# A change to a kernel

A Trainium2 kernel in raw Bass. Each change is traced through the code before it is run; then its result is given, and at the end why.

## The inputs

From the reference program:

~~~python
kernel_name = 'mk_decoder_preln_d4_seqx_r8_a053f0'
~~~

The reference program's inputs, by name, type and shape:

~~~text
x: float32 [8, 256, 128]
ctx_768: float32 [8, 256, 96]
L0_attn_Wq: float32 [128, 128]
L0_attn_Wk: float32 [128, 128]
L0_attn_Wv: float32 [128, 128]
L0_attn_rel_table: float32 [255, 16]
L0_attn_gamma: float32 [128]
L0_attn_beta: float32 [128]
L0_xattn_Wq: float32 [128, 1024]
L0_xattn_Wk: float32 [96, 1024]
L0_xattn_Wv: float32 [96, 1024]
L0_xattn_Wo: float32 [1024, 128]
L0_xattn_bo: float32 [128]
L0_ffn_gate_w: float32 [8, 128]
L0_ffn_gate_b: float32 [8]
L0_ffn_w1: float32 [8, 128, 512]
L0_ffn_b1: float32 [8, 512]
L0_ffn_w2: float32 [8, 512, 128]
L0_ffn_b2: float32 [8, 128]
L1_attn_w: float32 [128, 512]
L1_attn_u: float32 [128, 512]
L1_attn_bias: float32 [512]
L1_xattn_Wq: float32 [128, 512]
L1_xattn_Wk: float32 [96, 512]
L1_xattn_Wv: float32 [96, 512]
L1_xattn_Wout: float32 [512, 128]
L1_xattn_bout: float32 [128]
L1_ffn_gate_w: float32 [8, 128]
L1_ffn_w1: float32 [8, 128, 128]
L1_ffn_b1: float32 [8, 128]
L1_ffn_w2: float32 [8, 128, 128]
L1_ffn_b2: float32 [8, 128]
L1_ffn_w3: float32 [8, 128, 128]
L1_ffn_b3: float32 [8, 128]
L1_ffn_sw1: float32 [256, 128]
L1_ffn_sw2: float32 [256, 128]
L1_ffn_sw3: float32 [128, 256]
L2_attn_Wq: float32 [128, 128]
L2_attn_Wk: float32 [128, 128]
L2_attn_Wv: float32 [128, 128]
L2_attn_Wo: float32 [128, 128]
L2_attn_bo: float32 [128]
L2_xattn_Wq: float32 [128, 128]
L2_xattn_bq: float32 [128]
L2_xattn_Wk: float32 [96, 128]
L2_xattn_bk: float32 [128]
L2_xattn_Wv: float32 [96, 128]
L2_xattn_bv: float32 [128]
L2_xattn_Wo: float32 [128, 128]
L2_xattn_bo: float32 [128]
L2_ffn_router_w: float32 [16, 128]
L2_ffn_bias: float32 [16]
L2_ffn_gate_w: float32 [16, 128, 128]
L2_ffn_up_w: float32 [16, 128, 128]
L2_ffn_down_w: float32 [16, 128, 128]
L2_ffn_sh_gate_w: float32 [128, 256]
L2_ffn_sh_up_w: float32 [128, 256]
L2_ffn_sh_down_w: float32 [256, 128]
L3_attn_Wq: float32 [128, 128]
L3_attn_bq: float32 [128]
L3_attn_Wk: float32 [128, 128]
L3_attn_bk: float32 [128]
L3_attn_Wv: float32 [128, 128]
L3_attn_bv: float32 [128]
L3_attn_Wp: float32 [128, 128]
L3_attn_bp: float32 [128]
L3_xattn_w_q: float32 [128, 1024]
L3_xattn_w_k: float32 [96, 1024]
L3_xattn_w_v: float32 [96, 1024]
L3_xattn_w_o: float32 [1024, 128]
L3_xattn_b_o: float32 [128]
L3_ffn_gate_W: float32 [8, 128]
L3_ffn_W_gate: float32 [8, 512, 128]
L3_ffn_W_up: float32 [8, 512, 128]
L3_ffn_W_down: float32 [8, 128, 512]
~~~

## The kernel

This version passes the check below. Parts that the changes do not touch are left out, as marked.

~~~python
from contextlib import ExitStack
import numpy as np
import concourse.bass as bass
from concourse import mybir
F32 = mybir.dt.float32
BF16 = mybir.dt.bfloat16
F16 = mybir.dt.float16
ALU = mybir.AluOpType
ACT = mybir.ActivationFunctionType
AX = mybir.AxisListType
P = 128
B, S, D, CD = 8, 256, 128, 96
T = S // P
NT = B * T
TOK = B * S
# ... lines 16 to 30 left out
FFN = {
    "L0f": dict(chunks=[4] * 8, glu=False, ahead=1),
    "L2f": dict(chunks=[1] * 16 + [2], glu=True, ahead=2),
    "L3f": dict(chunks=[4] * 8, glu=True, ahead=1),
}
LAYERS = ["L0a", "L0x", "L0f", "L1a", "L1x", "L1f", "L2a", "L2x", "L2f", "L3a", "L3x", "L3f"]
HALO = 32
PADS = S + 2 * HALO
ROWS = {}
_at = 0
for _n, _w in [("L0x_bo", 128), ("L1x_bo", 128), ("L2a_bo", 128), ("L2x_bv", 128), ("L2x_bo", 128),
               ("L3a_bqkv", 384), ("L3a_bp", 128), ("L3x_bo", 128), ("L0f_b2", 1024), ("L1f_b2", 1024)]:
    ROWS[_n] = _at
    _at += _w
ROWS_W = _at
WIDE = {}
_at = 0
for _n, _w in [("gamma", 128), ("beta", 128), ("L0f_gb", 8), ("L2f_bias", 16), ("L1f_b3", 1024)]:
    WIDE[_n] = (_at, _w)
    _at += _w
# ... lines 51 to 57 stand in the diff
WEIGHTS = {}
def _place(layer, region, parts):
    at = 0
    for name, cols, rows in parts:
# ... lines 62 to 76 left out
GATES = {"L0f": (0, 8), "L1f": (8, 8), "L2f": (16, 16), "L3f": (32, 8)}
REGION_W = {"wL0a": 384, "wL1a": 1024, "wL2a": 512, "wL2x": 512, "wL3a": 512, "wL1x": 2048,
# ... lines 79 to 83 left out
BIAS_CHUNKS = 8
HALVES = 8
LAG = 1
I32, U32 = mybir.dt.int32, mybir.dt.uint32
# ... lines 88 to 93 stand in the diff
        if item[0] == "tail" and layer == LAYERS[-1]:
# ... lines 95 to 98 left out
    for layer in LAYERS:
        if layer in ATT:
# ... lines 101 to 134 left out
        elif layer in FFN:
            put(layer, -2, ("gate",))
            E = len(FFN[layer]["chunks"])
# ... lines 138 to 155 left out
    for layer in ["init"] + LAYERS:
# ... lines 157 to 166 left out
def build(nc, d, out):
    sched, order, bank_of, behind = side_schedule()
    last_block = LAYERS[-1]
# ... lines 170 to 175 left out
    for l in LAYERS:
        if l in ATT and ATT[l]["dh"] == 64:
            pair0[l] = n_pair
            n_pair += B * ATT[l]["H"] // 2
# ... lines 180 to 186 stand in the diff
            n_exp += B * len(FFN[l]["chunks"])
# ... lines 188 to 193 left out
        moved[k] = n_moved
# ... lines 195 to 201 stand in the diff
    PER_VAR = 2 if last_block == "L0a" else 1
# ... lines 203 to 213 left out
    with ExitStack() as ctx:
        def sb(name, shape, dt=F32):
            return ctx.enter_context(nc.sbuf_tensor(name, shape, dt))
        def sem(name):
            return ctx.enter_context(nc.semaphore(name))
        psS = [ctx.enter_context(nc.psum_tensor(f"psS{i}", [P, 512], F32)) for i in range(2)]
        psT = [ctx.enter_context(nc.psum_tensor(f"psT{i}", [P, 512], F32)) for i in range(2)]
        psO = [ctx.enter_context(nc.psum_tensor(f"psO{i}", [P, 512], F32)) for i in range(2)]
        psM = [ctx.enter_context(nc.psum_tensor(f"psM{i}", [P, 512], F32)) for i in range(2)]
# ... lines 223 to 226 left out
        qz = sb("qz", [P, 4096])
        kv = sb("kv", [P, 4096])
        prob = sb("prob", [P, 4, 512])
        probT = sb("probT", [P, 2, 512])
        o_sb = sb("o_sb", [P, 2, 512])
        oT = sb("oT", [P, 2048])
# ... lines 233 to 235 left out
        W = {r: sb(r, [P, w]) for r, w in REGION_W.items()}
        gw = sb("gw", [P, 40])
        bias_parts = sb("bias_parts", [P, ROWS_W], BF16)
        bias_raw = W["wA"][:, REGION_W["wA"] - 4096:REGION_W["wA"] - 4096 + ROWS_W]
        wide = sb("wide", [P, WIDE_W])
        cols = sb("cols", [P, COLS_W])
        ident = sb("ident", [P, P])
        ones = sb("ones", [P, P])
        onesb = sb("onesb", [P, P], BF16)
# ... lines 245 to 265 left out
        xn = sb("xn", [P, T, D])
        lg = sb("lg", [P, NT, 16])
        wexp = sb("wexp", [P, NT, 16])
# ... lines 269 to 281 left out
        la, sk_d, sk_e = (prob[:, 0, 128 * i:128 * i + 128].rearrange("p (n e) -> p n e", e=8) for i in range(3))
        sk_s, sk_l, sk_m = (prob[:, 1, 32 * i:32 * i + 32] for i in range(3))
        sk_col, sk_diag = prob[:, 1, 128:256], prob[:, 1, 256:264]
# ... lines 285 to 299 stand in the diff
        held, row_f, empty = cut(1664, 80), cut(1744, 40), cut(1784, 40)
        row_to, row_from = cut(1824, 40).bitcast(I32), cut(1864, 40).bitcast(I32)
        place_hot = oT[:, :].bitcast(BF16).rearrange("p (j n) -> p j n", n=P)
        tile_hot = kv[:, 2304:3584].bitcast(BF16).rearrange("p (j n) -> p j n", n=80)
        got = kv[:, 0:128 * ROOM].rearrange("p (i d) -> p i d", d=D)
        gotT = kv[:, 1024:1280].rearrange("p (i n) -> p i n", i=2)
        y_sb = kv[:, 1280:1792].rearrange("p (i d) -> p i d", i=4)
# ... lines 307 to 313 stand in the diff
        def k_pair(g):
# ... lines 315 to 339 left out
        def rel_bias(r, kt):
# ... lines 341 to 347 stand in the diff
        s_bias_zero = sem("s_bias_zero")
        s_bias_split = sem("s_bias_split")
# ... lines 350 to 382 left out
        s_xn = sem("s_xn")
# ... lines 384 to 407 left out
        s_routing_exp = sem("s_routing_exp")
        s_routing_in = sem("s_routing_in")
# ... lines 410 to 423 left out
        s_plan = sem("s_plan")
        s_xn_kept = sem("s_xn_kept")
        s_rt_dve = sem("s_rt_dve")
        s_rt_pe = sem("s_rt_pe")
        s_got = [sem(f"s_got{i}") for i in range(ROOM)]
        s_sent = [sem(f"s_sent{i}") for i in range(4)]
        s_tile_x = sem("s_tile_x")
        s_tile_xT = sem("s_tile_xT")
        s_tile_up = sem("s_tile_up")
        s_tile_silu = sem("s_tile_silu")
        s_tile_mid = sem("s_tile_mid")
        s_tile_turn = sem("s_tile_turn")
        s_tile_midT = sem("s_tile_midT")
        s_tile_down = sem("s_tile_down")
        s_tile_y = sem("s_tile_y")
        s_back = [sem(f"s_back{b}") for b in range(B)]
        s_final = sem("s_final")
# ... lines 441 to 444 left out
        def xT(layer):
            return xTs[:, LAYERS.index(layer) % 2, :]
# ... lines 447 to 449 left out
        def all_done(eng, layer):
            eng.wait_ge(s_side_done, moved[(before(layer), ("tail", B - 1))])
# ... lines 452 to 455 left out
        def _(sp):
# ... lines 457 to 462 left out
            for l in LAYERS:
# ... lines 464 to 469 left out
                if l == "L0a":
                    sp.dma_start(wide[:, :], d["wide"].broadcast_to([P, WIDE_W])).then_inc(s_load["vec"], 16)
                    sp.dma_start(cols[:, :], d["cols"]).then_inc(s_load["vec"], 16)
                    sp.dma_start(gw[:, :], d["gw"]).then_inc(s_load["gw"], 16)
                    sp.wait_ge(s_rel_ext, 32)
                    src = d["rel_ext"]
                    windows = bass.AP(tensor=src.tensor, offset=0, ap=[[16, P], [16 * P, 4], [1, 256]])
                    sp.dma_start(rel_rows, windows).then_inc(s_load["rel"], 16)
                    sp.dma_start(ctxT[:, :], d["ctxT"]).then_inc(s_load["ctx"], 16)
# ... lines 479 to 506 stand in the diff
        def _(pool):
            g = g_ = nc.gpsimd
            step = [0]
            def link(ins):
                step[0] += 1
                ins.then_inc(s_const, 1)
                pool.wait_ge(s_const, step[0])
# ... lines 514 to 541 left out
            def inverse_root():
                n = powers[0]
                powers[0] += 1
                pool.wait_ge(s_var, n + 1)
                g.tensor_tensor(rstd[:, :], ve[:, :], mhalf[:, :], ALU.pow).then_inc(s_rstd, 1)
# ... lines 547 to 589 left out
            def share_out(layer):
# ... lines 591 to 595 left out
                for s in range(-1, B * J + 9):
# ... lines 597 to 606 left out
                    if layer == "L0x" and 0 <= s < 5 * BIAS_CHUNKS - 5:
# ... lines 608 to 619 stand in the diff
                    g.memset(eights.rearrange("p (a i) -> p a i", i=8)[:, :, i:i + 1], float(8 ** i))
# ... lines 621 to 645 stand in the diff
            for b in range(B):
                inverse_root()
            for layer in LAYERS:
                if layer in ATT:
                    a = ATT[layer]
                    pool.wait_ge(s_load[layer], n_loads(layer))
# ... lines 652 to 682 left out
                elif layer == "L1f":
                    for b in range(B):
                        for e in range(8):
# ... lines 686 to 689 left out
                            g.tensor_tensor(x[:, T * b:T * b + T, :], x[:, T * b:T * b + T, :],
# ... lines 691 to 703 stand in the diff
            copy = lambda dst, src: a_.activation(dst, src, ACT.Copy)
            side = [0]
            def move(layer, item):
# ... lines 707 to 769 left out
                elif kind == "gate":
                    E = GATES[layer][1]
                    ins = copy(lg[:, :, 0:E], m[:, 0:NT * E].rearrange("p (n e) -> p n e", n=NT))
                ins.then_inc(s_side_done, 1)
            def moves(layer, step, late=None):
                for item in sched.get((layer, step), ()):
                    if late is None or late == (item[0] in LATE):
                        move(layer, item)
# ... lines 778 to 835 left out
            def experts(layer):
                f = FFN[layer]
                E = len(f["chunks"])
# ... lines 839 to 841 left out
                for n in range(-ahead, NE + 4):
                    if n + ahead < NE:
# ... lines 844 to 853 left out
                        else:
# ... lines 855 to 858 left out
                            for c in range(0, C, 2):
# ... lines 860 to 864 left out
                                ins.then_inc(s_hop, 1)
# ... lines 866 to 888 stand in the diff
                if layer in ATT:
                    attention(layer)
                elif layer in FFN:
                    moves(layer, -2)
                    if layer != "L3f":
                        if layer == "L2f":
# ... lines 895 to 902 stand in the diff
                            act.wait_ge(s_sk_in, k + 1)
                            if k % 2 == 0:
                                a_.activation(sk_e[:, :, :], sk_d[:, :, :], ACT.Exp).then_inc(s_sk_act, 1)
                            elif k == 1:
                                a_.activation(sk_l[:, 0:16], sk_s[:, 0:16], ACT.Ln).then_inc(s_sk_act, 1)
                            else:
                                a_.activation(sk_l[:, 0:8], psO[1][:, 0:8], ACT.Ln).then_inc(s_sk_act, 1)
                        for r in range(len(SINK_RUNS) + 1):
                            act.wait_ge(s_sk_in, 5 + 2 * r)
                            a_.activation(sk_e[:, :, :], la[:, :, :], ACT.Exp).then_inc(s_sk_act, 1)
# ... lines 913 to 919 stand in the diff
                    moves(layer, -2)
                    act.wait_ge(s_routing_in, rout_no[layer])
                    a_.activation(wexp[:, :, 0:8], lg[:, :, 0:8], ACT.Exp).then_inc(s_routing_exp, 1)
                    act.wait_ge(s_load["vec"], 32)
# ... lines 924 to 972 left out
        def _(pe):
# ... lines 974 to 976 left out
            def across(out_, in_):
                return nc.tensor.transpose(out_, in_, ident[:, :])
# ... lines 979 to 1086 left out
            def fills(layer, step, late=None):
                for item in sched.get((layer, step), ()):
                    if late is None or late == (item[0] in LATE):
                        fill(layer, item)
# ... lines 1091 to 1216 left out
            def experts(layer):
# ... lines 1218 to 1254 left out
                for n in range(-f["ahead"], NE + 4):
                    if n + f["ahead"] < NE:
                        up(n + f["ahead"])
                    if n >= -1:
# ... lines 1259 to 1309 stand in the diff
                for z in range(SLOTS + 2):
                    if z < SLOTS:
                        gate_up(z)
                    if 1 <= z <= SLOTS:
                        turn_mid(z - 1)
                    if z >= 2:
                        down(z - 2)
                    if z + 2 < SLOTS:
                        turn_rows(z + 2)
# ... lines 1319 to 1321 left out
            for layer in LAYERS:
# ... lines 1323 to 1330 left out
                elif layer in FFN:
# ... lines 1332 to 1334 left out
                    if layer == "L3f":
                        pe.wait_ge(s_sk_v, 1)
                        across(psO[0][:, 0:128], sk_col).then_inc(s_sk_pe, 1)
                        pe.wait_ge(s_sk_v, 2)
                        mm(psO[0][:, 0:8], ones[:, :], sk_diag, start=True, stop=True).then_inc(s_sk_pe, 1)
                        pe.wait_ge(s_sk_v, 3)
                        mm(psO[1][:, 0:8], ones[:, :], sk_s[:, 16:24], start=True, stop=True).then_inc(s_sk_in, 1)
# ... lines 1342 to 1349 stand in the diff
                    def from_x(b):
# ... lines 1351 to 1460 left out
        def _(dve):
# ... lines 1462 to 1464 left out
            def link(ins):
                steps[0] += 1
                ins.then_inc(s_dve, 1)
                dve.wait_ge(s_dve, steps[0])
# ... lines 1469 to 1506 left out
            def tail_moments(layer, b):
                moments(tiles(b), LN_EPS)
# ... lines 1509 to 1516 stand in the diff
                gt = qz[:, 0:n * E * E].rearrange("p (n e j) -> p n e j", n=n, e=E)
                eq = kv[:, 0:n * E * E].rearrange("p (n e j) -> p n e j", n=n, e=E)
                vj = src.unsqueeze(2).broadcast_to([P, n, E, E])
                ve_ = src.unsqueeze(3).broadcast_to([P, n, E, E])
                tt(gt, vj, ve_, ALU.is_gt)
                link(tt(eq, vj, ve_, ALU.is_equal))
                link(tt(eq, eq, tri[:, 0:E, 0:E].unsqueeze(1).broadcast_to([P, n, E, E]), ALU.mult))
                link(tt(gt, gt, eq, ALU.add))
                link(v.tensor_reduce(dst, gt, AX.X, ALU.add))
            def pick_four(b, i):
# ... lines 1527 to 1543 left out
                else:
# ... lines 1545 to 1548 left out
                    link(ts(c1, c1, 2.5, None, ALU.mult))
# ... lines 1550 to 1563 stand in the diff
                link(v.tensor_reduce(n_tiles, wide_grid, AX.X, ALU.add))
# ... lines 1565 to 1570 left out
                for i, one in enumerate((ra, rb)):
                    link(tt(taken, slot_of, one, ALU.mult))
                    link(v.tensor_reduce(slot[:, 16 * i:16 * i + 16], taken, AX.X, ALU.add))
# ... lines 1574 to 1591 stand in the diff
                link(v.tensor_reduce(expert_f, full_grid, AX.X, ALU.add))
# ... lines 1593 to 1599 stand in the diff
                link(tt(empty, empty, spare, ALU.mult))
# ... lines 1601 to 1628 stand in the diff
                wx = wexp[:, :, 0:E]
                rk = rank[:, 0:NT * E].rearrange("p (n e) -> p n e", n=NT)
                ra = r_a[:, 0:NT * E].rearrange("p (n e) -> p n e", n=NT)
                rb = r_b[:, 0:NT * E].rearrange("p (n e) -> p n e", n=NT)
                c0, c1, c2 = r_s[:, 0:16], r_s[:, 16:32], r_s[:, 32:48]
                dve.wait_ge(s_side_done, moved[(layer, ("gate",))])
# ... lines 1635 to 1650 stand in the diff
                    dve.wait_ge(s_routing_exp, rout_no[layer])
# ... lines 1652 to 1659 left out
                elif layer == "L2f":
# ... lines 1661 to 1680 left out
                    link(v.tensor_copy(r_b, rank))
# ... lines 1682 to 1692 stand in the diff
                    over_n = lambda z: z.unsqueeze(1).broadcast_to([P, NT, E])
                    row_f, col_f = sk_uv[:, 0:16], sk_uv[:, 16:24]
                    link(v.tensor_reduce(sk_m[:, 0:16], la, AX.X, ALU.max))
                    tt(sk_d, la, over_e(sk_m[:, 0:16], E), ALU.subtract).then_inc(s_sk_in, 1)
# ... lines 1697 to 1711 left out
                    for r, run in enumerate(SINK_RUNS):
# ... lines 1713 to 1730 left out
                        link(tt(la, la, over_e(sk_l[:, 0:16], E), ALU.add))
# ... lines 1732 to 1741 stand in the diff
                dve.wait_ge(s_load["ctx"], 16)
# ... lines 1743 to 1926 left out
            dve.wait_ge(s_load["x"], 16)
# ... lines 1928 to 1931 left out
# ... lines 1932 to 1940 stand in the diff
# ... lines 1941 to 2046 left out
def kernel(**a):
# ... lines 2048 to 2069 left out
    f["L2a_wo"] = a["L2_attn_Wo"].T
# ... lines 2071 to 2076 stand in the diff
    f["L1f_sg"], f["L1f_su"] = a["L1_ffn_sw1"].T, a["L1_ffn_sw2"].T
# ... lines 2078 to 2086 left out
    f["rows"] = np.concatenate([a["L0_xattn_bo"], a["L1_xattn_bout"], a["L2_attn_bo"], a["L2_xattn_bv"], a["L2_xattn_bo"],
                                a["L3_attn_bq"], a["L3_attn_bk"], a["L3_attn_bv"], a["L3_attn_bp"], a["L3_xattn_b_o"],
# ... lines 2089 to 2095 stand in the diff
    for name, z in f.items():
        z = np.ascontiguousarray(z)
# ... lines 2098 to 2105 stand in the diff
    return r.results[0]["out"].reshape(B, S, D)
~~~

## The check

Each version is built for the chip and then run in the instruction-level simulator with its race detector on. The run must end, and the outputs must be finite and agree with the reference within bounds. A version can fail by a data race, a semaphore race, a deadlock, NaN or inf, wrong values, a read of memory that it has not written, or a refusal by the build. The simulator fills memory that was never written with NaN and refuses most reads of bytes that still belong to an earlier tile.

## Change 1, to the kernel above

~~~diff
--- before.py
+++ after.py
@@ -51,7 +51,7 @@
 WIDE_W = _at
 COLS = {}
 _at = 0
-for _n, _w in [("L0f_b1", 32), ("L1a_b", 4), ("L1f_b1", 8), ("L2x_bq", 1), ("L2x_bk", 1)]:
+for _n, _w in [("L1a_b", 4), ("L1f_b1", 8), ("L2x_bq", 1), ("L2x_bk", 1)]:
     COLS[_n] = _at
     _at += _w
 COLS_W = _at
@@ -88,6 +88,7 @@
 SLOTS = 40
 ROOM = 6
 CHOSEN = 2 * TOK
+SORTED = ["L0f", "L3f"]
 def side_schedule():
     sched = {}
     def put(layer, step, item):
@@ -180,7 +181,7 @@
         elif l in ATT:
             quad0[l], small_no[l] = n_quad, len(small_no)
             n_quad += 4 * B
-        if l in FFN:
+        if l in FFN and l not in SORTED:
             per = sum(c if FFN[l]["glu"] else c // 2 for c in FFN[l]["chunks"])
             hop0[l], exp0[l] = n_hop, n_exp
             n_hop += B * per
@@ -195,7 +196,7 @@
     turn_of = sorted(order, key=order.get)
     glu_first, n_glu = {}, 0
     for l in LAYERS:
-        if l in FFN and FFN[l]["glu"]:
+        if l in FFN and FFN[l]["glu"] and l not in SORTED:
             glu_first[l] = hop0[l] - n_glu
             n_glu += B * sum(FFN[l]["chunks"])
     N_VAR = B * (1 + len([l for l in LAYERS if l != "L3f"]) + ("L0a" in LAYERS))
@@ -285,15 +286,18 @@
         sk_uv = prob[:, 1, 272:296]
         rank, r_a, r_b = (probT[:, :, :].rearrange("p a n -> p (a n)")[:, 256 * i:256 * i + 256] for i in range(3))
         r_s = probT[:, 1, 256:512]
-        plan = W["wL1x"]
-        cut = lambda at, n: plan[:, at:at + n]
+        prob_flat = prob[:, :, :].rearrange("p a n -> p (a n)")
+        cut = lambda at, n: qz[:, 3072 + at:3072 + at + n] if at < 1024 else prob_flat[:, at:at + n]
         below, same, earlier = (cut(64 * i, 64).bitcast(BF16) for i in range(3))
         apart, whole = cut(192, 128).bitcast(I32), cut(512, 128).bitcast(I32)
         iota, steps128, row_id, eights, spare = cut(320, 128), cut(448, 16), cut(464, 1), cut(466, 40), cut(1904, 40)
+        earliest = cut(1976, 8)
+        iota_b = cut(1984, 64).bitcast(BF16)
+        give = cut(1944, 32).rearrange("p (k n) -> p k n", k=2)
         picked, counted = cut(640, 64).bitcast(BF16), cut(704, 64).bitcast(BF16)
         slot_of, taken = (cut(768 + 128 * i, 128).rearrange("p (n e) -> p n e", e=8) for i in range(2))
         n_tiles, first_tile, last_tile, first_slot = (cut(1024 + 8 * i, 8) for i in range(4))
-        slot, tile_f, place_f = cut(1056, 32), cut(1184, 32), cut(1216, 32)
+        slot, tile_b, place_b = cut(1056, 32), cut(1184, 16).bitcast(BF16), cut(1216, 16).bitcast(BF16)
         slot_i, tile_i, place_i = (cut(1088 + 32 * i, 32).bitcast(I32) for i in range(3))
         grid, expert_f, words_f = cut(1280, 320), cut(1600, 40), cut(1640, 5)
         words = cut(1648, 5).bitcast(I32)
@@ -307,7 +311,11 @@
         gate_s = qz[:, 1024:2048].rearrange("p (i n) -> p i n", i=2)
         mid = qz[:, 2048:3072].rearrange("p (i n) -> p i n", i=2)
         midT = hT[:, :, :, :].rearrange("p a c n -> p (a c n)")[:, 0:1024].rearrange("p (i n) -> p i n", i=2)
-        y_back = W["wB"][:, :].rearrange("p (k n d) -> p k n d", k=2, d=D)
+        first_row = W["wA"][:, 8192:12288]
+        def y_back(layer, k):
+            return (oT if k else xT(layer)).rearrange("p (n d) -> p n d", d=D)
+        def z0(layer):
+            return SLOTS * SORTED.index(layer)
         set_of = lambda z: ((psS[0], psS[1]), (psT[0], psT[1]))[z % 2]
         def q_pair(g):
             return qz[:, 512 * (g % RING):512 * (g % RING) + 256]
@@ -341,7 +349,7 @@
             return qz[:, 2048 * (r % 2) + 1024 * kt:2048 * (r % 2) + 1024 * kt + 1024]
         def h_state(b):
             return qz[:, 1536 + 256 * (b % 2):1792 + 256 * (b % 2)]
-        s_load = {n: sem(f"s_load_{n}") for n in ["x", "ctx", "vec", "bias", "rel", "gw"] + LAYERS}
+        s_load = {n: sem(f"s_load_{n}") for n in ["x", "ctx", "vec", "b1", "bias", "rel", "gw"] + LAYERS}
         s_relbias = sem("s_relbias")
         s_rel_ext = sem("s_rel_ext")
         s_const = sem("s_const")
@@ -479,28 +487,37 @@
                     sp.wait_ge(s_bias_zero, 1)
                     for part in (0, 64, 96):
                         sp.dma_start(bias_raw[part:part + 1, :], d["rows"]).then_inc(s_load["bias"], 16)
+            def keep_rows(layer):
+                kept_view = d["kept_" + layer].rearrange("(n p) d -> p n d", p=P)
+                for b in range(B):
+                    sp.wait_ge(s_xn, B * LAYERS.index(layer) + b + 1)
+                    sp.dma_start(kept_view[:, T * b:T * b + T, :], xn[:, :, :]).then_inc(s_xn_kept, 16)
+            def bring_back(layer):
+                for i in range(4):
+                    sp.wait_ge(s_sent[i], 16 * ((z0(layer) + SLOTS) // 4))
+                y_view = d["ys_" + layer][0:CHOSEN, :].rearrange("(k n p) d -> p k n d", k=2, p=P)
+                for b in range(B):
+                    for k in range(2):
+                        sp.dma_start(y_back(layer, k)[:, T * b:T * b + T, :], y_view[:, k, T * b:T * b + T, :]).then_inc(s_back[b], 16)
+            keep_rows("L0f")
+            sp.wait_ge(s_bias_split, 5 * BIAS_CHUNKS)
+            sp.dma_start(first_row, d["L0f_b1"].broadcast_to([P, 4096])).then_inc(s_load["b1"], 16)
             for l in LAYERS:
                 if l not in FREED_BY:
                     continue
                 prev = FREED_BY[l]
+                if prev == "L0f":
+                    bring_back("L0f")
                 sp.wait_ge(s_side_done, moved[(prev, ("tail", B - 1))])
                 for k in WEIGHTS:
                     if k.startswith(l + "_"):
                         region, at, n, r = WEIGHTS[k]
                         sp.dma_start(W[region][0:r, at:at + n], d[k]).then_inc(s_load[l], 16)
             o_view = out.rearrange("(n p) d -> p n d", p=P)
-            kept_view = d["kept"].rearrange("(n p) d -> p n d", p=P)
+            keep_rows("L3f")
+            bring_back("L3f")
             for b in range(B):
-                sp.wait_ge(s_xn, B * LAYERS.index("L3f") + b + 1)
-                sp.dma_start(kept_view[:, T * b:T * b + T, :], xn[:, :, :]).then_inc(s_xn_kept, 16)
-            for i in range(4):
-                sp.wait_ge(s_sent[i], 16 * (SLOTS // 4))
-            y_view = d["ys"][0:CHOSEN, :].rearrange("(k n p) d -> p k n d", k=2, p=P)
-            for b in range(B):
-                for k in range(2):
-                    sp.dma_start(y_back[:, k, T * b:T * b + T, :], y_view[:, k, T * b:T * b + T, :]).then_inc(s_back[b], 16)
-            for b in range(B):
-                sp.wait_ge(s_final, b + 1)
+                sp.wait_ge(s_final, B * SORTED.index("L3f") + b + 1)
                 sp.dma_start(o_view[:, T * b:T * b + T, :], x[:, T * b:T * b + T, :]).then_inc(s_out, 16)
             sp.wait_ge(s_out, 16 * B)
         @block.gpsimd
@@ -608,12 +625,12 @@
                         pool.wait_ge(s_pair_norm, 2 * (g0 + s + 1) + 2)
                         pool.wait_ge(s_rstd, powers[0])
                         split_biases(s + 5)
+            plans = [0]
             def ready_plan():
-                done = [0]
                 def then(ins):
-                    done[0] += 1
+                    plans[0] += 1
                     ins.then_inc(s_plan, 1)
-                    pool.wait_ge(s_plan, done[0])
+                    pool.wait_ge(s_plan, plans[0])
                 g.memset(below, 1.0)
                 g.iota(apart, [[1, P]], base=1024, channel_multiplier=-1)
                 for i in range(8):
@@ -621,25 +638,30 @@
                 then(g.iota(whole, [[1, P]], base=0, channel_multiplier=0))
                 then(g.affine_select(out=below, in_=below, compare_op=ALU.is_gt, fill=0.0, base=0,
                                      pattern=[[1, P]], channel_multiplier=-1))
+                g.tensor_copy(iota_b, whole)
                 then(g.tensor_copy(iota, whole))
                 then(g.iota(whole, [[0, P]], base=0, channel_multiplier=1))
                 g.tensor_scalar(steps128, iota[:, 0:16], 128.0, 1.0, ALU.mult, ALU.mult)
                 then(g.tensor_copy(row_id, whole[:, 0:1]))
                 then(g.iota(whole[:, 0:40], [[P, 40]], base=CHOSEN + P, channel_multiplier=1))
                 then(g.tensor_copy(spare, whole[:, 0:40]))
-            def carry_rows():
-                pool.wait_ge(s_xn_kept, 16 * B)
-                pool.wait_ge(s_rt_dve, 7)
+                then(g.iota(whole[:, 0:8], [[-1, 8]], base=8, channel_multiplier=0))
+                then(g.tensor_copy(earliest, whole[:, 0:8]))
+            def carry_rows(layer):
+                nth, base = SORTED.index(layer), z0(layer)
+                pool.wait_ge(s_xn_kept, 16 * B * (nth + 1))
+                pool.wait_ge(s_rt_dve, 7 * nth + 7)
                 def fetch(z):
-                    if z >= ROOM:
-                        pool.wait_ge(s_tile_x, z - ROOM + 1)
-                    g.indirect_dma_start(got[:, z % ROOM, :], None, d["kept"],
-                                         bass.IndirectOffsetOnAxis(row_from[:, z:z + 1].bitcast(U32), 0)).then_inc(s_got[z % ROOM], 16)
+                    at = (base + z) % ROOM
+                    if base + z >= ROOM:
+                        pool.wait_ge(s_tile_x, base + z - ROOM + 1)
+                    g.indirect_dma_start(got[:, at, :], None, d["kept_" + layer],
+                                         bass.IndirectOffsetOnAxis(row_from[:, z:z + 1].bitcast(U32), 0)).then_inc(s_got[at], 16)
                 for z in range(ROOM):
                     fetch(z)
                 for z in range(SLOTS):
-                    pool.wait_ge(s_tile_y, z + 1)
-                    g.indirect_dma_start(d["ys"], bass.IndirectOffsetOnAxis(row_to[:, z:z + 1].bitcast(U32), 0),
+                    pool.wait_ge(s_tile_y, base + z + 1)
+                    g.indirect_dma_start(d["ys_" + layer], bass.IndirectOffsetOnAxis(row_to[:, z:z + 1].bitcast(U32), 0),
                                          y_sb[:, z % 4, :], None).then_inc(s_sent[z % 4], 16)
                     if z + ROOM < SLOTS:
                         fetch(z + ROOM)
@@ -691,13 +713,14 @@
                                             o_sb[:, n % 2, 0:256].rearrange("p (t d) -> p t d", t=T),
                                             ALU.add).then_inc(s_pacc, 1)
                         inverse_root()
-                elif layer != "L3f":
-                    if layer == "L3a":
+                else:
+                    if layer in SORTED:
+                        all_done(pool, layer)
                         ready_plan()
-                    for b in range(B):
-                        inverse_root()
-                else:
-                    carry_rows()
+                        carry_rows(layer)
+                    if layer != "L3f":
+                        for b in range(B):
+                            inverse_root()
         @block.scalar
         def _(act):
             a_ = nc.scalar
@@ -866,23 +889,25 @@
                                 hop += 1
                     if n >= -1:
                         moves(layer, n)
-            def chosen_experts():
+            def chosen_experts(layer):
+                base = z0(layer)
                 for z in range(-2, SLOTS + 2):
                     if z + 2 < SLOTS:
-                        act.wait_ge(s_tile_x, z + 3)
-                        if z >= 0:
-                            act.wait_ge(s_tile_up, z + 1)
+                        act.wait_ge(s_tile_x, base + z + 3)
+                        if base + z >= 0:
+                            act.wait_ge(s_tile_up, base + z + 1)
                         copy(gotT[:, z % 2, :], psM[z % 2][:, 0:128]).then_inc(s_tile_xT, 1)
-                    if 0 <= z < SLOTS:
-                        act.wait_ge(s_tile_up, z + 1)
+                    if 0 <= z < SLOTS and layer == "L3f":
+                        act.wait_ge(s_tile_up, base + z + 1)
                         if z >= 2:
-                            act.wait_ge(s_tile_mid, z - 1)
+                            act.wait_ge(s_tile_mid, base + z - 1)
                         a_.activation(gate_s[:, z % 2, :], set_of(z)[0][:, :], ACT.Silu).then_inc(s_tile_silu, 1)
                     if 1 <= z <= SLOTS:
-                        act.wait_ge(s_tile_turn, z)
+                        act.wait_ge(s_tile_turn, base + z)
                         if z >= 3:
-                            act.wait_ge(s_tile_down, z - 2)
-                        copy(midT[:, (z - 1) % 2, :], psO[(z - 1) % 2][:, :]).then_inc(s_tile_midT, 1)
+                            act.wait_ge(s_tile_down, base + z - 2)
+                        a_.activation(midT[:, (z - 1) % 2, :], psO[(z - 1) % 2][:, :],
+                                      ACT.Copy if layer == "L3f" else ACT.Gelu).then_inc(s_tile_midT, 1)
             for b in range(B):
                 moves("init", b)
             for layer in LAYERS:
@@ -895,8 +920,10 @@
                             act.wait_ge(s_side_done, moved[(layer, ("gate",))])
                         else:
                             act.wait_ge(s_routing_in, rout_no[layer])
-                        a_.activation(wexp[:, :, 0:GATES[layer][1]], lg[:, :, 0:GATES[layer][1]],
-                                      ACT.Exp if layer == "L0f" else ACT.Sigmoid).then_inc(s_routing_exp, 1)
+                        if layer == "L0f":
+                            a_.activation(give[:, 1, :], give[:, 0, :], ACT.Exp).then_inc(s_routing_exp, 1)
+                        else:
+                            a_.activation(wexp[:, :, 0:16], lg[:, :, 0:16], ACT.Sigmoid).then_inc(s_routing_exp, 1)
                     if layer == "L3f":
                         a_.preload_act_table_set("natural_log_exp_and_others")
                         for k in range(4):
@@ -913,7 +940,10 @@
                             if r < len(SINK_RUNS):
                                 act.wait_ge(s_sk_in, 6 + 2 * r)
                                 a_.activation(sk_l[:, 0:24], sk_uv, ACT.Ln).then_inc(s_sk_act, 1)
-                        chosen_experts()
+                    if layer in SORTED:
+                        chosen_experts(layer)
+                        for n in range(-1, B * len(FFN[layer]["chunks"]) + 4):
+                            moves(layer, n)
                         continue
                     experts(layer)
                 elif layer == "L1f":
@@ -1259,51 +1289,58 @@
                         fills(layer, n)
                     if 0 <= n < NE:
                         down(n)
-            def plan_rows():
-                pe.wait_ge(s_rt_dve, 1)
+            def plan_rows(layer):
+                nth = SORTED.index(layer)
+                pe.wait_ge(s_rt_dve, 7 * nth + 1)
                 mm(psS[0][:, 0:128], below, picked, start=True, stop=False)
                 mm(psS[1][:, 0:128], picked, onesb[:, :], start=True, stop=True).then_inc(s_rt_pe, 1)
-                pe.wait_ge(s_rt_dve, 2)
+                pe.wait_ge(s_rt_dve, 7 * nth + 2)
                 mm(psS[0][:, 0:128], counted, earlier, start=False, stop=True)
                 mm(psS[1][:, 128:136], counted, same[:, 0:8], start=True, stop=True).then_inc(s_rt_pe, 1)
-                pe.wait_ge(s_rt_dve, 5)
+                pe.wait_ge(s_rt_dve, 7 * nth + 5)
                 for j in range(32):
                     if j == 16:
-                        pe.wait_ge(s_rt_dve, 6)
+                        pe.wait_ge(s_rt_dve, 7 * nth + 6)
                     ins = mm(psM[0][:, 0:80], place_hot[:, j, :], tile_hot[:, j, :], start=j == 0, stop=j == 31)
                 ins.then_inc(s_rt_pe, 1)
-            def chosen_experts():
-                pe.wait_ge(s_rt_dve, 7)
+            def chosen_experts(layer):
+                nth, base = SORTED.index(layer), z0(layer)
+                pe.wait_ge(s_rt_dve, 7 * nth + 7)
                 word = [pe.value_load(words[0:1, k:k + 1]) for k in range(5)]
                 part_of = [(word[z // 8] >> (3 * (z % 8))) & 7 for z in range(SLOTS)]
                 def expert_cols(name, z, at, n):
-                    base = WEIGHTS["L3f_" + name][1]
-                    return W["wA"][:, bass.ds(part_of[z] * 512 + (base + at), n)]
+                    first = WEIGHTS[layer + "_" + name][1]
+                    return W["wA"][:, bass.ds(part_of[z] * 512 + (first + at), n)]
                 def turn_rows(z):
-                    pe.wait_ge(s_got[z % ROOM], 16 * (z // ROOM + 1))
+                    at = (base + z) % ROOM
+                    pe.wait_ge(s_got[at], 16 * ((base + z) // ROOM + 1))
                     if z >= 2:
-                        pe.wait_ge(s_tile_xT, z - 1)
-                    across(psM[z % 2][:, 0:128], got[:, z % ROOM, :]).then_inc(s_tile_x, 1)
+                        pe.wait_ge(s_tile_xT, base + z - 1)
+                    across(psM[z % 2][:, 0:128], got[:, at, :]).then_inc(s_tile_x, 1)
                 def gate_up(z):
-                    pe.wait_ge(s_tile_xT, z + 1)
+                    pe.wait_ge(s_tile_xT, base + z + 1)
                     if z >= 2:
-                        pe.wait_ge(s_tile_mid, z - 1)
-                    mm(set_of(z)[0][:, :], gotT[:, z % 2, :], expert_cols("gate", z, 0, 512), start=True, stop=True)
+                        pe.wait_ge(s_tile_mid, base + z - 1)
+                    if layer == "L3f":
+                        mm(set_of(z)[0][:, :], gotT[:, z % 2, :], expert_cols("gate", z, 0, 512), start=True, stop=True)
                     mm(set_of(z)[1][:, :], gotT[:, z % 2, :], expert_cols("up", z, 0, 512), start=True, stop=True).then_inc(s_tile_up, 1)
                 def turn_mid(z):
-                    pe.wait_ge(s_tile_mid, z + 1)
+                    pe.wait_ge(s_tile_mid, base + z + 1)
                     if z >= 2:
-                        pe.wait_ge(s_tile_midT, z - 1)
+                        pe.wait_ge(s_tile_midT, base + z - 1)
                     for c in range(4):
                         ins = across(psO[z % 2][:, P * c:P * c + P], mid[:, z % 2, P * c:P * c + P])
                     ins.then_inc(s_tile_turn, 1)
                 def down(z):
-                    pe.wait_ge(s_tile_midT, z + 1)
+                    o = psM[z % 2][:, 128:256]
+                    pe.wait_ge(s_tile_midT, base + z + 1)
                     if z >= 2:
-                        pe.wait_ge(s_tile_y, z - 1)
+                        pe.wait_ge(s_tile_y, base + z - 1)
                     for c in range(4):
-                        ins = mm(psM[z % 2][:, 128:256], midT[:, z % 2, P * c:P * c + P], expert_cols("down", z, P * c, P),
-                                 start=c == 0, stop=c == 3)
+                        ins = mm(o, midT[:, z % 2, P * c:P * c + P], expert_cols("down", z, P * c, P),
+                                 start=c == 0, stop=c == 3 and layer == "L3f")
+                    if layer == "L0f":
+                        ins = mm(o, onesb[:, :], bias_parts[:, bass.ds(part_of[z] * P + ROWS["L0f_b2"], P)], start=False, stop=True)
                     ins.then_inc(s_tile_down, 1)
                 turn_rows(0)
                 turn_rows(1)
@@ -1342,8 +1379,11 @@
                         for it in range(1, SINK_ITERS):
                             pe.wait_ge(s_sk_v, it + 3)
                             mm(psO[it % 2][:, 0:8], ones[:, :], sk_s[:, 16:24], start=True, stop=True).then_inc(s_sk_pe, 1)
-                        plan_rows()
-                        chosen_experts()
+                    if layer in SORTED:
+                        plan_rows(layer)
+                        chosen_experts(layer)
+                        for n in range(-1, B * len(FFN[layer]["chunks"]) + 4):
+                            fills(layer, n)
                         continue
                     experts(layer)
                 elif layer == "L1a":
@@ -1509,8 +1549,9 @@
             def tail_center(layer, b):
                 if normed[0]:
                     dve.wait_ge(s_side_full, tail_order[normed[0] - 1] + 1)
-                if layer == "L3x" and b:
-                    dve.wait_ge(s_xn_kept, 16 * b)
+                after = LAYERS[LAYERS.index(layer) + 1] if layer in LAYERS else ""
+                if after in SORTED and b:
+                    dve.wait_ge(s_xn_kept, 16 * (B * SORTED.index(after) + b))
                 normed[0] += 1
                 center(xn, tiles(b)).then_inc(s_xn, 1)
             def largest_first(src, n, E, dst):
@@ -1550,14 +1591,15 @@
                     link(tt(wx, wx, c1.unsqueeze(2).broadcast_to([P, T, 16]), ALU.mult))
             def over_e(col, E):
                 return col.unsqueeze(2).broadcast_to([P, NT, E])
-            def assign_slots(ra, rb):
+            def assign_slots(layer, ra, rb):
+                nth = SORTED.index(layer)
                 both = picked.rearrange("p (n e) -> p n e", e=8)
                 over_n = lambda z: z.unsqueeze(1).broadcast_to([P, NT, 8])
                 over_8 = lambda z: z.unsqueeze(2).broadcast_to([P, 8, 8])
                 tt(both, ra, rb, ALU.add).then_inc(s_rt_dve, 1)
-                dve.wait_ge(s_rt_pe, 1)
+                dve.wait_ge(s_rt_pe, 3 * nth + 1)
                 v.tensor_copy(counted, psS[1][:, 0:128]).then_inc(s_rt_dve, 1)
-                dve.wait_ge(s_rt_pe, 2)
+                dve.wait_ge(s_rt_pe, 3 * nth + 2)
                 wide_grid = grid[:, 0:128].rearrange("p (e j) -> p e j", j=16)
                 link(tt(wide_grid, psS[1][:, 128:136].unsqueeze(2).broadcast_to([P, 8, 16]),
                         steps128.unsqueeze(1).broadcast_to([P, 8, 16]), ALU.is_gt))
@@ -1574,18 +1616,18 @@
                 link(v.tensor_copy(slot_i, slot))
                 ts(tile_i, slot_i, 7, None, ALU.logical_shift_right)
                 link(ts(place_i, slot_i, P - 1, None, ALU.bitwise_and))
-                v.tensor_copy(tile_f, tile_i).then_inc(s_rt_dve, 1)
-                v.tensor_copy(place_f, place_i).then_inc(s_rt_dve, 1)
-                dve.wait_ge(s_rt_dve, 4)
+                v.tensor_copy(tile_b, tile_i).then_inc(s_rt_dve, 1)
+                v.tensor_copy(place_b, place_i).then_inc(s_rt_dve, 1)
+                dve.wait_ge(s_rt_dve, 7 * nth + 4)
                 hot = tile_hot[:, :, 0:40]
-                link(tt(hot, iota[:, 0:40].unsqueeze(1).broadcast_to([P, 32, 40]),
-                        tile_f.unsqueeze(2).broadcast_to([P, 32, 40]), ALU.is_equal))
+                link(tt(hot, iota_b[:, 0:40].unsqueeze(1).broadcast_to([P, 32, 40]),
+                        tile_b.unsqueeze(2).broadcast_to([P, 32, 40]), ALU.is_equal))
                 ts(tile_hot[:, :, 40:80], hot, row_id, None, ALU.mult)
-                tt(hot, hot, iota[:, 1:33].unsqueeze(2).broadcast_to([P, 32, 40]), ALU.mult)
+                tt(hot, hot, iota_b[:, 1:33].unsqueeze(2).broadcast_to([P, 32, 40]), ALU.mult)
                 for i in range(2):
                     js = slice(16 * i, 16 * i + 16)
-                    tt(place_hot[:, js, :], iota.unsqueeze(1).broadcast_to([P, 16, P]),
-                       place_f[:, js].unsqueeze(2).broadcast_to([P, 16, P]), ALU.is_equal).then_inc(s_rt_dve, 1)
+                    tt(place_hot[:, js, :], iota_b.unsqueeze(1).broadcast_to([P, 16, P]),
+                       place_b[:, js].unsqueeze(2).broadcast_to([P, 16, P]), ALU.is_equal).then_inc(s_rt_dve, 1)
                 full_grid = grid[:, :].rearrange("p (s e) -> p s e", e=8)
                 link(tt(full_grid, last_tile.unsqueeze(1).broadcast_to([P, SLOTS, 8]),
                         iota[:, 0:40].unsqueeze(2).broadcast_to([P, SLOTS, 8]), ALU.is_le))
@@ -1593,7 +1635,7 @@
                 link(stt(expert_f, expert_f, 7.0, eights, ALU.min, ALU.mult))
                 link(v.tensor_reduce(words_f, expert_f.rearrange("p (a i) -> p a i", i=8), AX.X, ALU.add))
                 link(v.tensor_copy(words, words_f))
-                dve.wait_ge(s_rt_pe, 3)
+                dve.wait_ge(s_rt_pe, 3 * nth + 3)
                 link(v.tensor_copy(held, psM[0][:, 0:80]))
                 link(ts(empty, held[:, 0:40], 0.5, None, ALU.is_lt))
                 link(stt(row_f, held[:, 0:40], float(P), held[:, 40:80], ALU.mult, ALU.add))
@@ -1601,28 +1643,59 @@
                 link(tt(row_f, row_f, empty, ALU.add))
                 link(ts(row_to, row_f, float(-P), None, ALU.add))
                 ts(row_from, row_to, TOK - 1, None, ALU.bitwise_and).then_inc(s_rt_dve, 1)
-            def chosen_experts():
+            def chosen_experts(layer):
+                nth, base = SORTED.index(layer), z0(layer)
+                if layer == "L0f":
+                    dve.wait_ge(s_load["b1"], 16)
+                    word = [dve.value_load(words[0:1, k:k + 1]) for k in range(5)]
                 for z in range(SLOTS + 3):
                     if z < SLOTS:
-                        dve.wait_ge(s_tile_silu, z + 1)
+                        if layer == "L3f":
+                            dve.wait_ge(s_tile_silu, z + 1)
+                            other = gate_s[:, z % 2, :]
+                        else:
+                            dve.wait_ge(s_tile_up, base + z + 1)
+                            part = (word[z // 8] >> (3 * (z % 8))) & 7
+                            other = first_row[:, bass.ds(part * 512, 512)]
                         if z >= 2:
-                            dve.wait_ge(s_tile_turn, z - 1)
-                        tt(mid[:, z % 2, :], gate_s[:, z % 2, :], set_of(z)[1][:, :], ALU.mult).then_inc(s_tile_mid, 1)
+                            dve.wait_ge(s_tile_turn, base + z - 1)
+                        tt(mid[:, z % 2, :], set_of(z)[1][:, :], other, ALU.mult if layer == "L3f" else ALU.add).then_inc(s_tile_mid, 1)
                     if 2 <= z < SLOTS + 2:
                         y = z - 2
-                        dve.wait_ge(s_tile_down, y + 1)
-                        if y >= 4:
-                            dve.wait_ge(s_sent[y % 4], 16 * (y // 4))
+                        dve.wait_ge(s_tile_down, base + y + 1)
+                        if base + y >= 4:
+                            dve.wait_ge(s_sent[y % 4], 16 * ((base + y) // 4))
                         v.tensor_copy(y_sb[:, y % 4, :], psM[y % 2][:, 128:256]).then_inc(s_tile_y, 1)
-                for b in range(B):
-                    dve.wait_ge(s_back[b], 32)
-                    for k in range(2):
-                        for t in range(T):
-                            n = T * b + t
-                            ins = stt(x[:, n, :], y_back[:, k, n, :], sk_e[:, n, k:k + 1], x[:, n, :], ALU.mult, ALU.add)
-                        if k == 0:
-                            link(ins)
-                    ins.then_inc(s_final, 1)
+            def add_back(layer, b):
+                nth = SORTED.index(layer)
+                dve.wait_ge(s_back[b], 32 * (nth + 1))
+                for k in range(2):
+                    for t in range(T):
+                        n = T * b + t
+                        share_k = sk_e[:, n, k:k + 1] if layer == "L3f" else give[:, k, n:n + 1]
+                        ins = stt(x[:, n, :], y_back(layer, k)[:, n, :], share_k, x[:, n, :], ALU.mult, ALU.add)
+                    if k == 0:
+                        link(ins)
+                ins.then_inc(s_final, 1)
+                dve.wait_ge(s_final, B * nth + b + 1)
+            def top_two(src, E, ra, rb):
+                c0, c1, c2 = r_s[:, 0:16], r_s[:, 16:32], r_s[:, 32:48]
+                hits = r_s[:, 48:176].rearrange("p (n e) -> p n e", e=8)
+                rest = r_a[:, 128:256].rearrange("p (n e) -> p n e", e=8)
+                for one, top, of in ((ra, c0, src), (rb, c1, rest)):
+                    if of is rest:
+                        link(stt(rest, ra, -3e38, src, ALU.mult, ALU.add))
+                    link(v.tensor_reduce(top, of, AX.X, ALU.max))
+                    link(tt(hits, of, over_e(top, E), ALU.is_equal))
+                    link(tt(hits, hits, earliest.unsqueeze(1).broadcast_to([P, NT, E]), ALU.mult))
+                    link(v.tensor_reduce(c2, hits, AX.X, ALU.max))
+                    link(tt(one, hits, over_e(c2, E), ALU.is_equal))
+            def ready_prefix(layer):
+                dve.wait_ge(s_plan, 9 * SORTED.index(layer) + 9)
+                link(ts(apart, apart, 7, None, ALU.bitwise_and))
+                link(v.tensor_copy(whole, apart))
+                link(ts(same, whole, 0.0, None, ALU.is_equal))
+                link(tt(earlier, same, below, ALU.mult))
             def routing(layer):
                 at, E = GATES[layer]
                 g = lg[:, :, 0:E]
@@ -1635,16 +1708,14 @@
                 if layer == "L0f":
                     dve.wait_ge(s_load["vec"], 32)
                     link(tt(g, g, wide_of("L0f_gb").unsqueeze(1).broadcast_to([P, NT, E]), ALU.add))
-                    link(v.tensor_reduce(c0, g, AX.X, ALU.max))
-                    largest_first(g, NT, E, rk)
-                    link(tt(g, g, over_e(c0, E), ALU.subtract))
-                    ts(rk, rk, 1.5, None, ALU.is_lt).then_inc(s_routing_in, 1)
+                    ready_prefix(layer)
+                    top_two(g, E, ra, rb)
+                    tt(give[:, 0, :], c1, c0, ALU.subtract).then_inc(s_routing_in, 1)
+                    assign_slots(layer, ra, rb)
                     dve.wait_ge(s_routing_exp, rout_no[layer])
-                    dve.wait_ge(s_routing_in, 1)
-                    link(tt(wx, wx, rk, ALU.mult))
-                    link(v.tensor_reduce(c1, wx, AX.X, ALU.add))
-                    link(v.reciprocal(c2, c1))
-                    link(tt(wx, wx, over_e(c2, E), ALU.mult))
+                    link(ts(give[:, 0, :], give[:, 1, :], 1.0, None, ALU.add))
+                    link(v.reciprocal(give[:, 0, :], give[:, 0, :]))
+                    link(tt(give[:, 1, :], give[:, 1, :], give[:, 0, :], ALU.mult))
                 elif layer == "L1f":
                     link(v.tensor_reduce(c0, g, AX.X, ALU.max))
                     tt(g, g, over_e(c0, E), ALU.subtract).then_inc(s_routing_in, 1)
@@ -1682,11 +1753,7 @@
                     for i in range(4):
                         pick_four(0, i)
                 elif layer == "L3f":
-                    dve.wait_ge(s_plan, 7)
-                    link(ts(apart, apart, 7, None, ALU.bitwise_and))
-                    link(v.tensor_copy(whole, apart))
-                    link(ts(same, whole, 0.0, None, ALU.is_equal))
-                    link(tt(earlier, same, below, ALU.mult))
+                    ready_prefix(layer)
                     link(v.memset(sk_col, 0.0))
                     link(ts(la, g, -1.0 / float(np.float32(SINK_EPS)), None, ALU.mult))
                     by_col = lambda z: z.rearrange("p n e -> p e n")
@@ -1732,10 +1799,8 @@
                         tt(la, la, over_n(sk_l[:, 16:24]), ALU.add).then_inc(s_sk_in, 1)
                     dve.wait_ge(s_sk_act, 5 + 2 * len(SINK_RUNS))
                     link(stt(sk_e, sk_e, FLT_MIN, sk_e, ALU.is_ge, ALU.mult))
-                    largest_first(sk_e, NT, E, rk)
-                    ts(ra, rk, 0.0, None, ALU.is_equal)
-                    link(ts(rb, rk, 1.0, None, ALU.is_equal))
-                    assign_slots(ra, rb)
+                    top_two(sk_e, E, ra, rb)
+                    assign_slots(layer, ra, rb)
             def find_nan():
                 all_done(dve, "L2x")
                 dve.wait_ge(s_scaled, scaled_no["L2x"])
@@ -1932,9 +1997,17 @@
             for layer in LAYERS:
                 if layer in ATT:
                     attention(layer)
-                elif layer == "L3f":
+                elif layer in SORTED:
                     routing(layer)
-                    chosen_experts()
+                    chosen_experts(layer)
+                    for b in range(B + 1):
+                        if b < B:
+                            add_back(layer, b)
+                        if layer != last_block:
+                            if b:
+                                tail_center(layer, b - 1)
+                            if b < B:
+                                tail_moments(layer, b)
                 elif layer in FFN:
                     routing(layer)
                     glu_hop0 = glu_first.get(layer, 0)
@@ -2071,6 +2144,7 @@
     f["L2x_wo"] = a["L2_xattn_Wo"]
     f["L1a_w"], f["L1a_u"] = a["L1_attn_w"], a["L1_attn_u"]
     f["L0f_up"] = by_expert(a["L0_ffn_w1"])
+    f["L0f_b1"] = a["L0_ffn_b1"].reshape(1, -1)
     f["L0f_down"] = chunked(a["L0_ffn_w2"].reshape(-1, D))
     for n in ("1", "2", "3"):
         f["L1f_w" + n] = by_expert(a["L1_ffn_w" + n].transpose(0, 2, 1))
@@ -2089,7 +2163,7 @@
                                 a["L0_ffn_b2"].reshape(-1), a["L1_ffn_b2"].reshape(-1)])[None]
     f["wide"] = np.concatenate([a["L0_attn_gamma"], a["L0_attn_beta"], a["L0_ffn_gate_b"], a["L2_ffn_bias"],
                                 a["L1_ffn_b3"].reshape(-1)])[None]
-    f["cols"] = np.concatenate([a["L0_ffn_b1"].reshape(-1, P).T, a["L1_attn_bias"].reshape(4, P).T, a["L1_ffn_b1"].T,
+    f["cols"] = np.concatenate([a["L1_attn_bias"].reshape(4, P).T, a["L1_ffn_b1"].T,
                                 a["L2_xattn_bq"][turn][:, None], a["L2_xattn_bk"][turn][:, None]], 1)
     nc = bacc.Bacc("TRN2", target_bir_lowering=False, num_devices=1)
     arrays, d = {}, {}
@@ -2098,8 +2172,9 @@
         arrays["in_" + name] = z
         d[name] = nc.dram_tensor("in_" + name, z.shape, mybir.dt.from_np(z.dtype), kind="ExternalInput").ap()
     d["rel_ext"] = nc.dram_tensor("rel_ext", (528, 16), F32, kind="Internal").ap()
-    d["kept"] = nc.dram_tensor("kept", (TOK, D), F32, kind="Internal").ap()
-    d["ys"] = nc.dram_tensor("ys", (CHOSEN + SLOTS * P, D), F32, kind="Internal").ap()
+    for l in SORTED:
+        d["kept_" + l] = nc.dram_tensor("kept_" + l, (TOK, D), F32, kind="Internal").ap()
+        d["ys_" + l] = nc.dram_tensor("ys_" + l, (CHOSEN + SLOTS * P, D), F32, kind="Internal").ap()
     out = nc.dram_tensor("out", (TOK, D), F32, kind="ExternalOutput").ap()
     build(nc, d, out)
     r = run_bass_kernel_spmd(nc, [arrays], core_ids=[0])
~~~

### Trace

1. The hunks, in order.
- `COLS` and `f["cols"]` both lose the 32 `L0f_b1` columns.
- `SORTED = ["L0f", "L3f"]`; `hop0`, `exp0` and `glu_first` skip those layers.
- `plan` leaves `W["wL1x"]` for `qz[:, 3072:4096]` and `prob_flat[:, 1024:2048]`. New cuts are `earliest`, `iota_b`, `give`; `tile_b` and `place_b` become bf16.
- `first_row` is `wA` 8192:12288. `y_back` becomes `xT(layer)` and `oT`. `s_load["b1"]` is new.
- SP: `keep_rows`, `bring_back`, the b1 load. Pool: `ready_plan` has two more steps; `carry_rows(layer)`.
- ACT, PE, DVE: `chosen_experts(layer)` with base 0 or 40, then side moves and fills.
- DVE: `add_back`, `top_two`, `ready_prefix`, L0f routing, the main loop.
- DRAM: `kept_*` and `ys_*` per layer.

2. Do the new cuts collide? The qz part holds 0..1023: below/same/earlier 0..191, apart 192..319, iota 320..447, steps128 448..463, row_id 464, eights 466..505, whole 512..639, picked and counted 640..767, slot_of and taken 768..1023. In prob: slot 1056..1087, integers 1088..1183, tile_b 1184..1199, place_b 1216..1231, grid 1280..1599, then to row_from 1903, spare 1904..1943, give 1944..1975, earliest 1976..1983, iota_b 1984..2047. No cut crosses 1024 or another. `mid` ends at qz 3072. The sinkhorn views use prob rows 0 and 1 (flat 0..1023), so they are clear.

3. Who else holds qz and prob when Pool writes them? Pool now executes `all_done(pool, layer)` first, the wait on the previous layer's `("tail", B - 1)` copy. That follows L0x or L3x completely.

4. Plan counts. The `then` calls are: whole, below, iota, whole, row_id, whole, spare, then whole and earliest: 9. `dve.wait_ge(s_plan, 9 * SORTED.index(layer) + 9)` gives 9 and 18, and `plans[0]` persists. `g.tensor_copy(iota_b, whole)` has no increment, but the next copy does and is waited on before `whole` is rewritten. Each core handles its own partitions in its own order, which is what the Trainium skill states for GPSIMD. Closed.

5. bf16 exactness. tile 0..39, place 0..127, `iota_b` 0..127 and the factor `iota_b[:, 1:33]` 1..32 are all integers below 256, hence exact. `tile_b` is 16 words, so 32 bf16 values.

6. `top_two`. First pass: c0 is the maximum, hits times earliest (8..1) selects the lowest index, `link` after each. Second pass: `rest` is `ra * -3e38 + src`, finite, in `r_a[:, 128:256]`, beside `ra` in 0:128. `hits` is r_s 48..175, past c2. In L0f the difference c1-c0 goes to `give[:, 0]`, ACT writes its exp to `give[:, 1]`; DVE waits `s_routing_exp` before forming 1/(1+e) and e/(1+e). That is the softmax over the two kept logits, matching the removed renormalisation.

7. Keeping rows. `keep_rows("L0f")` waits for s_xn 17..24; init and L0a made 16, so L0x makes these. `tail_center("L0x", b)` waits `16 * b`; DMA b cannot be issued before centre b, so the count cannot be mixed. For L3x it waits 128+16b. Pool waits for 128, then 256.

8. Can SP block L0x? `keep_rows("L0f")` stands before all `FREED_BY` loads. A stall needs an earlier layer there; the table is left out. Likewise `if prev == "L0f": bring_back("L0f")` needs exactly one such layer, reached before any load that waits on a later tail. The printed lines do not settle this; wA being L0f's and later L3f's region makes a reuse of wA after L0f plausible.

9. b1 and its region. `bias_raw` starts where `first_row` starts. SP waits `s_bias_split` at 40 before overwriting, the end of the splits that Pool runs in L0x. The increments per split are left out. DVE waits `s_load["b1"]`, 16. PE's use of `bias_parts` follows through `s_tile_mid`, `s_tile_turn`, `s_tile_midT`, so after the split.

10. Tile pipeline, L0f. z=0: `gate_up(0)` waits xT 1; DVE waits up 1, adds `first_row` (PSUM in0, SBUF in1, one PSUM input) and increments mid; `turn_mid(0)` waits mid 1; ACT applies Gelu after turn 1; `down(0)` waits midT 1. z=20: up into psS[1] waits mid 19, so tile 18's read is done. z=39: `down(39)` comes at PE z=41, and DVE copies y=39 at z=41. Every wait has an earlier producer.

11. Tile pipeline, L3f, base 40. First fetch: slot 40%6=4, fetch waits tile_x 35; L0f brought z=4,10,..,34 there, six, 96; `turn_rows(0)` waits 16*7=112. Slot 0 had seven fetches; z=2 waits 16*8=128. `s_sent[0]` before y=0 is 160, ten sends. `bring_back` waits 160 and 320. `s_tile_silu` counts from zero, used by L3f alone. Correct.

12. Accumulation in psM. The Trainium skill's PSUM page says a first matmul clears a whole bank's bits in the quadrant. In L0f the group is four fp32 matmuls plus `onesb` against `bias_parts`, `stop=True` on the last; `turn_rows(z + 2)` into that bank comes after the whole `down(z - 2)`. No interleaved group. The bias slice `part*128 + ROWS["L0f_b2"]` stays inside its 1024.

13. Bank collision of `turn_rows(z+2)` with DVE's copy? `turn_rows(2)` at z=0 precedes any down. At z=4 `turn_rows(6)` writes psM[0] after `down(2)`, while DVE copies y=2 from psM[0]. Is that ordered? `turn_rows(6)` waits xT 5, got and nothing on `s_tile_y`, so DVE's read of columns 128..255 can coincide with a transpose to columns 0..127 of that bank. The old L3f lines had exactly this order with the same waits and passed the check, so this is existing behaviour of the printed kernel under that check, unchanged in kind by the base offset.

14. DVE registers. `words` is written under `link`, whose wait completes before `dve.value_load`. `& 7` bounds part, so `ds(part*512, 512)` ends by 4096. PE repeats its five loads for the second layer.

15. Return path. `y_back(L0f)` writes xTs half 0 (index 2) and `oT`; the gate matmul and `place_hot` readers finished before the last send. L0f's tails write half 1. `s_back` is 32 then 64. `add_back` links k=0 before k=1 and waits `s_final` b+1 before the moments; L3f's count is 8+b+1, which SP awaits.

16. After the loop, PE and ACT run the L0f side items from n=-1, the range `experts` used. Tails need s_xn, which follows `add_back`; `center(b-1)` precedes `moments(b)`, and Pool reaches its eight `inverse_root` calls after the last send. Non-tail items in L0f, if any, would write psM without waiting for the last y copy; the schedule lines are left out.

17. Weighing. No printed line breaks. The riskiest new accesses are the overwrite of `wA` 8192:12288, closed by `sp.wait_ge(s_bias_split, 5 * BIAS_CHUNKS)`, and `y_back` over `oT` and `xT`, closed by the `s_sent` waits. What remains is SP's order through `FREED_BY` and unseen side items. The forecast is a pass.

Verdict before the run: it passes the check (chance of passing: 69 in 100).

### Result

The version failed with a data race.

~~~text
PsumBankConflict: PSUM bank conflict (core 0): DVE READ(psM0) and the earlier PE WRITE(psM0) both use PSUM bank 6, partitions 0-31, and nothing orders them: the earlier instruction is PE instruction #2737 and engine DVE is only synchronized with PE instructions through #2736.
Prior Instruction I-13981 :  PE Matmult wait:S[s_tile_xT]>=3 out=[dt.float32@psM0_set:[[512, 128], [1, 128]]] in=[dt.float32@ident_set:[[128, 128], [1, 128]], dt.float32@kv_set+512:[[4096, 128], [1, 128]]] start_tensor_calc=True stop_tensor_calc=True is_transpose=True tile_size=(128, 128) tile_position=(0, 0)  update:S[s_tile_x]++1
Current Instruction I-31106 : DVE TensorCopy wait:S[s_tile_down]>=1 out=[dt.float32@kv_set+1280:[[4096, 128], [1, 128]]] in=[dt.float32@psM0_set+128:[[512, 128], [1, 128]]]  update:S[s_tile_y]++1
~~~

## Trying a fix

The message pairs DVE's copy of slot y=0 (`s_tile_down>=1`, reading psM0 from column 128) with PE #2737, the transpose waiting `s_tile_xT>=3`: `turn_rows(4)`, issued right after `down(0)`, #2736. Both use bank 6. In L3f, ACT copies slot 4's transpose before `Silu` of slot 2, and DVE waits for `s_tile_silu` 3 before copying y=0. Step 13 missed that chain. The new L0f branch replaces it with `dve.wait_ge(s_tile_up, base + z + 1)`, which precedes `turn_rows(z + 2)`. A repair must put both the transpose and ACT's read of slot y+4 before copy y: a DVE wait for `s_tile_xT` base+y+5. A PE wait on `s_tile_y` would leave ACT's order to further reasoning. Any non-tail item in the new fills after `chosen_experts` would likewise lack a wait for the last copies and would likely collide.

~~~diff
--- before.py
+++ after.py
@@ -1383,4 +1383,5 @@
                         plan_rows(layer)
                         chosen_experts(layer)
+                        pe.wait_ge(s_tile_y, z0(layer) + SLOTS)
                         for n in range(-1, B * len(FFN[layer]["chunks"]) + 4):
                             fills(layer, n)
@@ -1664,4 +1665,6 @@
                         y = z - 2
                         dve.wait_ge(s_tile_down, base + y + 1)
+                        if y + 4 < SLOTS:
+                            dve.wait_ge(s_tile_xT, base + y + 5)
                         if base + y >= 4:
                             dve.wait_ge(s_sent[y % 4], 16 * ((base + y) // 4))
~~~

ACT's copy of slot y+4 follows its transpose, so both now precede DVE's copy y. That ACT copy needs up y+3, and its transpose needs down y+1, neither of which needs copy y, so no cycle forms. Slot y+6 is fetched only after `s_tile_y` y+1. The final `s_tile_y` count is 40 or 80. Left-out side items and the later reuse of xT, oT and wA may still hold a fault that this one hid. Chance of passing: 70 in 100.

The patched version passed the check.

The patch cures the fault: the new wait puts slot y+4's transpose and ACT's read before copy y; not run on a chip. That overlap is given up in L0f; in L3f the Silu chain already orders it. "A repair must put both" is false: in L0f, a PE wait on `s_tile_y` before that transpose would put both after the copy. The PE wait before the fills guesses at left-out items; no run tested it alone.

## Why change 1 failed

Two engines may not use one PSUM bank and quadrant unordered, even at disjoint columns. The message applies that rule, and the Trainium skill's PSUM page measures `PSUM_COLLISION` and wrong reads on trn2 for such pairs. Before the change only L3f ran this pipeline, and its Silu wait protected the copy through ACT's earlier `act.wait_ge(s_tile_x, z + 3)`. A chip whose accesses overlapped would be harmed; not run there.

The trace in hindsight. Step 13 reached the right bank and the right kind of pair, then closed it with "The old L3f lines had exactly this order with the same waits and passed the check". The waits are not the same: the diff puts `dve.wait_ge(s_tile_silu, z + 1)` under `if layer == "L3f"`. Steps 10 and 11 had recorded both facts, "DVE waits up 1" and `s_tile_silu` "used by L3f alone", without asking what else the Silu wait ordered. Step 13 also went from `turn_rows(2)` to `turn_rows(6)` and skipped `turn_rows(4)`, the first to conflict.

Step 17's "No printed line breaks" is therefore false. ACT's `copy(gotT[:, z % 2, :], psM[z % 2][:, 0:128])` and DVE's y copy were unordered in that bank in L0f too; this pair was not run separately, and the patched version's `s_tile_xT` wait orders it as well.

To carry over. When a variant of a pipeline drops a stage, list what the dropped stage's semaphore ordered through its engine's earlier waits, and check each of those pairs again under the wait that replaces it: in SBUF by bytes, in PSUM by bank and quadrant.
